# A change to a kernel

A Trainium2 kernel in raw Bass. Each change is traced through the code before it is run; then its result is given, and at the end why.

## The inputs

From the reference program:

~~~python
kernel_name = 'mk_gnn_resnorm_d1_gnn_r8_cb563f'
_drawn_inputs = setup_inputs
def setup_inputs(seed: int=0):
    np.random.seed(seed)
    _w = jnp.asarray
    def _rec_inputs():
        import jax
        import jax.numpy as jnp
        _gk = jax.random.key(seed)
        x = -0.0008691 + 1 * jax.random.normal(jax.random.fold_in(_gk, 1), (12500, 128), jnp.float32)
        _s = jax.random.randint(jax.random.fold_in(_gk, 2), (100000,), 0, 12500, jnp.int32)
        _d = jax.random.randint(jax.random.fold_in(_gk, 3), (100000,), 0, 12500, jnp.int32)
        _loop = jnp.arange(12500, dtype=jnp.int32)
        src = jnp.concatenate([_s, _d, _loop])
        dst = jnp.concatenate([_d, _s, _loop])
        _o = jnp.argsort(dst, stable=True)
        src = src[_o]
        dst = dst[_o]
        return (x, src, dst)
    x, src, dst = _rec_inputs()
    def _L0_gnn_setup():
        import jax, jax.numpy as jnp
        import numpy as np
        N_NODES = 1250
        N_EDGES = 80000
        D_IN = 128
        D_OUT = 128
        key = jax.random.key(seed)
        ks = jax.random.split(key, 8)
        x = jax.random.normal(ks[0], (N_NODES, D_IN), dtype=jnp.float32)
        edge_index = jax.random.randint(ks[1], (2, N_EDGES), 0, N_NODES, dtype=jnp.int64)
        batch = jnp.zeros((N_NODES,), dtype=jnp.int64)
        s_in = 1.0 / np.sqrt(D_IN)
        s_out = 1.0 / np.sqrt(D_OUT)
        W_lin = jax.random.uniform(ks[2], (D_OUT, D_IN), jnp.float32, -s_in, s_in)
        b_lin = jax.random.uniform(ks[3], (D_OUT,), jnp.float32, -s_in, s_in)
        W_gate = jax.random.uniform(ks[4], (1, D_IN), jnp.float32, -s_in, s_in)
        b_gate = jax.random.uniform(ks[5], (1,), jnp.float32, -s_in, s_in)
        W_out = jax.random.uniform(ks[6], (D_OUT, D_OUT), jnp.float32, -s_out, s_out)
        b_out = jax.random.uniform(ks[7], (D_OUT,), jnp.float32, -s_out, s_out)
        return {'x': x, 'edge_index': edge_index, 'batch': batch, 'W_lin': W_lin, 'b_lin': b_lin, 'W_gate': W_gate, 'b_gate': b_gate, 'W_out': W_out, 'b_out': b_out}
    _L0_gnn_all = _L0_gnn_setup()
    _L0_gnn_in = {k: v for k, v in _L0_gnn_all.items() if k in ('W_lin', 'b_lin', 'W_gate', 'b_gate', 'W_out', 'b_out')}
    del _L0_gnn_all
    return {'x': x, 'src': src, 'dst': dst, 'L0_gnn_W_lin': _L0_gnn_in['W_lin'], 'L0_gnn_b_lin': _L0_gnn_in['b_lin'], 'L0_gnn_W_gate': _L0_gnn_in['W_gate'], 'L0_gnn_b_gate': _L0_gnn_in['b_gate'], 'L0_gnn_W_out': _L0_gnn_in['W_out'], 'L0_gnn_b_out': _L0_gnn_in['b_out']}
def setup_inputs(seed=0):
    import zlib
    import numpy as np
    out = dict(_drawn_inputs(seed))
    spreads = {}
    factors = {}
    for name, (base, spread) in spreads.items():
        noise = np.random.default_rng([zlib.crc32(name.encode()), seed]).standard_normal(out[name].shape)
        drawn = base * np.exp(spread * noise) if base else spread * noise
        out[name] = jnp.asarray(drawn.astype(out[name].dtype))
    for name, factor in factors.items():
        out[name] = (out[name] * factor).astype(out[name].dtype)
    return out
~~~

## The kernel

This version passes the check below. Parts that the changes do not touch are left out, as marked.

~~~python
import numpy as np
import concourse.bass as bass
from concourse import mybir
from contextlib import ExitStack
F32 = mybir.dt.float32
BF16 = mybir.dt.bfloat16
I32 = mybir.dt.int32
ALU = mybir.AluOpType
ACT = mybir.ActivationFunctionType
AX = mybir.AxisListType
ENGINE = mybir.EngineType
P = 128
NODES, FEAT, EDGES = 12500, 128, 212500
BLOCKS = -(-NODES // P)
LAST_ROWS = NODES - (BLOCKS - 1) * P
DST_BITS, PLACE_BITS = 14, 8
BLOCK_SHIFT = DST_BITS + PLACE_BITS
KEY_BASE = 0x40000000
PAD_PLACE = 255
DST_MASK, PLACE_MASK = (1 << DST_BITS) - 1, (1 << PLACE_BITS) - 1
LAST_KEY = KEY_BASE | (BLOCKS - 1) << BLOCK_SHIFT | PAD_PLACE << DST_BITS
LOG_COLS, LOG_ROWS = 8, 7
BIG = 7
LOG_BIG = LOG_COLS + LOG_ROWS
LOG_KEYS = LOG_BIG + 3
BCOLS = 1 << LOG_COLS
COLS = BIG * BCOLS
KEYS = P * COLS
HALF = COLS // 2
BANK = 512
PARTS = [(0, 4), (4, 7)]
LAG = 2
MAIN_COLS = 1656
REST_ROWS, REST_COLS = 14, 38
PAD_AT = MAIN_COLS + REST_COLS
TAIL_ROWS = 16
LO, HI, HCOLS = 16, 7, 4
EDGE_COLS = 1696
HGROUPS = EDGE_COLS // HCOLS
T = 40
CHUNKS = 44
TILES = (EDGES + BLOCKS * (P - 1)) // P
BATCH = 4
NB = T // BATCH
EARLY = 4 * BATCH
WIDTH = FEAT + 1
ROW = FEAT + 2
NODE_ROWS, NODE_COLS = 125, 100
GATE_COLS = 10
NEG = -1.0e30
GB = 7
GROUPS = BLOCKS // GB
def check_shapes():
    assert P * MAIN_COLS + REST_ROWS * REST_COLS == EDGES and NODE_ROWS * NODE_COLS == NODES
    assert EARLY % BATCH == 0 and CHUNKS % 4 == 0 and (CHUNKS - 1) * T + EARLY < TILES <= CHUNKS * T and (CHUNKS + 1) * T * P < KEYS + TAIL_ROWS * P
    assert PAD_AT + BLOCKS <= COLS and PAD_AT <= EDGE_COLS <= COLS and PARTS[1][0] * BCOLS <= MAIN_COLS and HALF >= GB * FEAT and GB == 7
    assert LO * HI >= BLOCKS and BLOCKS % GB == 0 and GROUPS % 2 == 0
def as_float(bits):
    return float(np.array([bits], np.uint32).view(np.float32)[0])
def graph_attention(nc, x, src, dst, w_lin, b_lin, w_gate, b_gate, w_out, b_out, out):
    check_shapes()
    with ExitStack() as ctx:
        def sb(name, shape, dt=F32):
            return ctx.enter_context(nc.sbuf_tensor(name, shape, dt))
        def sem(name):
            return ctx.enter_context(nc.semaphore(name))
        table = nc.dram_tensor("node_table", (NODES, ROW), F32).ap()
        skeys = nc.dram_tensor("sorted_keys", (1 + KEYS + TAIL_ROWS * P,), I32).ap()
        rows_a, rows_b = sb("rows_a", [P, COLS]), sb("rows_b", [P, COLS])
        turn_a, turn_b = sb("turn_a", [P, COLS]), sb("turn_b", [P, COLS])
        src_i, dst_i = turn_a.ap().bitcast(I32), turn_b.ap().bitcast(I32)
        part_i = rows_b.ap().bitcast(I32)
        lohi_b = turn_b.ap().bitcast(BF16)
        nodes_sb = sb("nodes_sb", [P, 13000])
        node_rows = nodes_sb[0:NODE_ROWS, 0:NODE_COLS * ROW].rearrange("p (n f) -> p n f", f=ROW)
        sums = nodes_sb[:, 0:BLOCKS * WIDTH]
        arena = sb("arena", [P, 23 * EDGE_COLS // 2 + EDGE_COLS])
        onehot = arena[:, 0:23 * EDGE_COLS // 2].bitcast(BF16).rearrange("p (g c k) -> p g c k", c=LO + HI, k=HCOLS)
        part2_i = arena[:, 23 * EDGE_COLS // 2:23 * EDGE_COLS // 2 + EDGE_COLS].bitcast(I32)
        gathered_rows = [arena[:, k * T * ROW:(k + 1) * T * ROW].rearrange("p (t f) -> p t f", f=ROW) for k in range(2)]
        gate_prod = sb("gate_prod", [P, GATE_COLS, FEAT])
        gate_junk = sb("gate_junk", [P, FEAT])
        gate_sum = sb("gate_sum", [P, NODE_COLS])
        wg = sb("wg", [P, FEAT])
        bg = sb("bg", [P, 1])
        iota_i, iota_row = sb("iota_i", [P, P], I32), sb("iota_row", [P, P])
        part_idx_i, part_idx = sb("part_idx_i", [P, 1], I32), sb("part_idx", [P, 1])
        ident = sb("ident", [P, P])
# ... lines 89 to 131 left out
        def again(buf, k, width):
            return buf[:, k * HALF:k * HALF + GB * width].rearrange("p (c f) -> p c f", f=width)
        x_grp, y_grp, pooled = ([again(buf, k, FEAT) for k in range(2)] for buf in (rows_a, rows_b, turn_a))
        resid = [again(turn_b, k, FEAT) for k in range(2)]
        pooled_t = [arena[:, k * HALF:k * HALF + GB * P].rearrange("p (c f) -> p c f", f=P) for k in range(2)]
        free_at = 2 * T * ROW
        inv_den = arena[:, free_at:free_at + BLOCKS]
        ratio = arena[:, free_at + BLOCKS:free_at + 2 * BLOCKS]
        share = arena[:, free_at + 2 * BLOCKS:free_at + 8 * BLOCKS].rearrange("p (b k) -> p b k", k=6)
# ... lines 141 to 150 left out
        bank = [ctx.enter_context(nc.psum_tensor(f"bank{k}", [P, 512], F32)) for k in range(8)]
        hist_ps = bank[7][0:LO * HCOLS, 0:HI * HCOLS].rearrange("p (h k) -> p h k", k=HCOLS)
        count_ps = bank[6][:, 0:HI * LO]
        gate_rows = bank[4][0:T, 0:P]
        tile_block_ps, tile_pen_ps, tile_max_ps = bank[6][0:1, 256:256 + T], bank[6][0:1, 384:384 + T], bank[5][0:1, 128:128 + T]
        carry_ps = bank[5][0:T, 192:193]
        prep_ps = bank[6][:, 0:2 * T].rearrange("p (a t) -> p a t", a=2)
        expo_ps = bank[7][:, 0:2 * T].rearrange("p (a t) -> p a t", a=2)
        def tile_ps(slot):
            return bank[slot // 2][:, (slot % 2) * 256:(slot % 2) * 256 + WIDTH]
        src_loaded, dst_loaded, x_loaded, weights_loaded = sem("src_loaded"), sem("dst_loaded"), sem("x_loaded"), sem("weights_loaded")
        iotas_ready, consts_ready = sem("iotas_ready"), sem("consts_ready")
        prod_ready, prod_used, gates_ready, ones_ready = sem("prod_ready"), sem("prod_used"), sem("gates_ready"), sem("ones_ready")
        table_stored, keys_stored, zero_ready = sem("table_stored"), sem("keys_stored"), sem("zero_ready")
        onehots_ready, hist_ready, spread_ready, counts_ready = sem("onehots_ready"), sem("hist_ready"), sem("spread_ready"), sem("counts_ready")
        wo_turned, wo_copied, wc_ready, wc_copied = sem("wo_turned"), sem("wo_copied"), sem("wc_ready"), sem("wc_copied")
        bias_iota_ready, bias_split, bias_spread, bias_copied = sem("bias_iota_ready"), sem("bias_split"), sem("bias_spread"), sem("bias_copied")
# ... lines 168 to 173 left out
        rows_gathered = [sem(f"rows_gathered{k}") for k in range(2)]
        gather_buf_free, late_gathered = sem("gather_buf_free"), sem("late_gathered")
        gates_turned, run_max_done, tile_max_turned, carry_done, carry_turned = (
            sem("gates_turned"), sem("run_max_done"), sem("tile_max_turned"), sem("carry_done"), sem("carry_turned"))
# ... lines 178 to 195 left out
        def cols_of(g):
            return slice(PARTS[g][0] * BCOLS, PARTS[g][1] * BCOLS)
        def banks_of(k, back, g):
            lo, hi = PARTS[g][0] * BCOLS, PARTS[g][1] * BCOLS
            for n in range(2):
                at = lo + n * BANK
                yield bank[4 * back + 2 * g + n], at, min(BANK, hi - at), 4 * (k - LOG_COLS - 1) + 2 * back + n + 1
        def loop(engine, start, end):
            return nc.Fori(start, end, engines=[engine], hint_back_edge=True)
        block = ctx.enter_context(nc.Block())
        def group_of(a, g, parts):
            if parts == "whole":
                return a[bass.ds(g * GB * P, GB * P), :].rearrange("(c p) f -> p c f", p=P)
            if parts == "full":
                return a[g * GB * P:g * GB * P + (GB - 1) * P, :].rearrange("(c p) f -> p c f", p=P)
            return a[NODES - LAST_ROWS:NODES, :]
        @block.sync
        def _(sp):
            main, rest = slice(0, P * MAIN_COLS), slice(P * MAIN_COLS, EDGES)
            sp.dma_start(src_i[:, 0:MAIN_COLS], src[main].rearrange("(p n) -> p n", n=MAIN_COLS)).then_inc(src_loaded, 16)
            sp.wait_ge(blank_ready, 1)
            sp.dma_start(src_i[0:REST_ROWS, MAIN_COLS:PAD_AT], src[rest].rearrange("(p n) -> p n", n=REST_COLS)).then_inc(src_loaded, 16)
            sp.dma_start(dst_i[:, 0:MAIN_COLS], dst[main].rearrange("(p n) -> p n", n=MAIN_COLS)).then_inc(dst_loaded, 16)
            sp.dma_start(dst_i[0:REST_ROWS, MAIN_COLS:PAD_AT], dst[rest].rearrange("(p n) -> p n", n=REST_COLS)).then_inc(dst_loaded, 16)
            sp.dma_start(node_rows[:, :, 0:FEAT], x.rearrange("(p n) f -> p n f", n=NODE_COLS)).then_inc(x_loaded, 16)
            sp.wait_ge(gates_ready, 1)
            sp.wait_ge(ones_ready, 1)
            sp.dma_start(table.rearrange("(p n) f -> p n f", n=NODE_COLS), node_rows).then_inc(table_stored, 16)
            sp.wait_ge(zero_ready, 1)
            sp.dma_start(skeys[0:1].rearrange("(a n) -> a n", a=1), zero_key[:, :]).then_inc(keys_stored, 16)
            sp.dma_start(skeys[1 + KEYS:].rearrange("(p n) -> p n", n=P), iota_i[0:TAIL_ROWS, :]).then_inc(keys_stored, 16)
            def store_keys(g):
                sp.wait_ge(steps_done[g], all_steps)
                lo, hi = PARTS[g]
                sp.dma_start(skeys[1 + lo * P * BCOLS:1 + hi * P * BCOLS].rearrange("(b p c) -> p b c", p=P, c=BCOLS),
                             rows_a.ap().bitcast(I32)[:, cols_of(g)].rearrange("p (b c) -> p b c", c=BCOLS)).then_inc(part_stored[g], 16)
            def load_chunk(i, par):
                for shift in range(3):
                    sp.dma_start(k3[par][:, shift, :],
                                 skeys[bass.ds(i * (T * P) + shift, T * P)].rearrange("(t n) -> t n", n=P)).then_inc(k3_loaded[par], 16)
            store_keys(0)
            sp.wait_ge(keys_stored, 32)
            sp.wait_ge(part_stored[0], 16)
            load_chunk(0, 0)
# ... lines 240 to 247 left out
            load_chunk(CHUNKS - 1, 1)
            def load_x(g, par, last=False):
                if last:
                    sp.dma_start(x_grp[par][:, 0:GB - 1, :], group_of(x, g, "full")).then_inc(x_in[par], 16)
                    sp.dma_start(x_grp[par][0:LAST_ROWS, GB - 1, :], group_of(x, g, "rest")).then_inc(x_in[par], 16)
                else:
                    sp.dma_start(x_grp[par][:, :, :], group_of(x, g, "whole")).then_inc(x_in[par], 16)
            def store(g, par, last=False):
                sp.wait_ge(out_ready, g + 1)
                if last:
                    sp.dma_start(group_of(out, g, "full"), y_grp[par][:, 0:GB - 1, :]).then_inc(stored[par], 16)
                    sp.dma_start(group_of(out, g, "rest"), y_grp[par][0:LAST_ROWS, GB - 1, :]).then_inc(stored[par], 16)
                else:
                    sp.dma_start(group_of(out, g, "whole"), y_grp[par][:, :, :]).then_inc(stored[par], 16)
            def step(g, par, last=False):
                sp.wait_ge(y_used, g + 3)
                load_x(g + 2, par, last)
                store(g, par)
# ... lines 266 to 273 left out
            store(GROUPS - 1, 1, last=True)
            sp.wait_ge(stored[0], 16 * (GROUPS // 2))
            sp.wait_ge(stored[1], 16 * (GROUPS // 2 + 1))
            sp.wait_ge(table_stored, 16)
        @block.gpsimd
        def _(pool):
            pool.iota(iota_i[:, :], [[1, P]], base=0, channel_multiplier=0)
            pool.iota(part_idx_i[:, :], [[1, 1]], base=0, channel_multiplier=1)
            pool.iota(padkey_i[:, :], [[1, BLOCKS]], base=0, channel_multiplier=0)
            pool.iota(diag_i[:, :, :], [[-1, HCOLS], [-HCOLS, LO]], base=0, channel_multiplier=1)
            pool.drain().then_inc(iotas_ready, 1)
            pool.wait_ge(x_loaded, 16)
            pool.wait_ge(weights_loaded, 16 * 6)
            pool.memset(node_rows[:, :, FEAT:FEAT + 1], 1.0).then_inc(ones_ready, 1)
            for c in range(NODE_COLS // GATE_COLS):
                if c > 0:
                    pool.wait_ge(prod_used, c)
                pool.tensor_tensor(gate_prod[0:NODE_ROWS], node_rows[:, c * GATE_COLS:(c + 1) * GATE_COLS, 0:FEAT],
                                   wg[0:NODE_ROWS].unsqueeze(1).to_broadcast([NODE_ROWS, GATE_COLS, FEAT]),
                                   ALU.mult).then_inc(prod_ready, 1)
            pool.wait_ge(table_stored, 16)
            pool.memset(sums, 0.0).then_inc(sums_blank, 1)
            pool.wait_ge(hist_ready, 1)
            pool.iota(bias_at_i[:, :, :, :], [[-6, GB], [-1, 3], [1, 6 * GB]], base=0, channel_multiplier=-3)
            pool.drain().then_inc(bias_iota_ready, 1)
            def gather(par, tiles, gathered):
                for t in tiles:
                    pool.indirect_dma_start(out=gathered_rows[par][:, t, :], out_offset=None, in_=table[:, :],
                                            in_offset=bass.IndirectOffsetOnAxis(ap=gather_at[par][:, t:t + 1], axis=0)
                                            ).then_inc(gathered, 16)
            def gather_chunks(j, last=False):
                for c in range(4):
                    par = c % 2
                    pool.wait_ge(prep_copied, 4 * j + (c + 1))
                    pool.wait_ge(gather_buf_free, 4 * j + (c + 1))
                    pool.nop(nofuse=True)
                    early = EARLY if last and c == 3 else T
                    gather(par, range(early), rows_gathered[par])
                    gather(par, range(early, TILES - (CHUNKS - 1) * T if last and c == 3 else T), late_gathered)
            with loop(ENGINE.Pool, 0, CHUNKS // 4 - 1) as j:
                gather_chunks(j)
            gather_chunks(CHUNKS // 4 - 1, last=True)
            def pool_group(g, par):
                if not (isinstance(g, int) and g < 2):
                    pool.wait_ge(pooled_turned, g - 1)
                here = sums[:, bass.ds(g * GB * WIDTH, GB * WIDTH)].rearrange("p (c w) -> p c w", w=WIDTH)
                pool.tensor_tensor(pooled[par][:, :, :], here[:, :, 0:FEAT],
                                   inv_den[:, bass.ds(g * GB, GB)].unsqueeze(2).to_broadcast([P, GB, FEAT]),
                                   ALU.mult).then_inc(pooled_ready, 1)
            pool.wait_ge(dens_ready, 1)
            pool_group(0, 0)
            pool_group(1, 1)
            with loop(ENGINE.Pool, 1, GROUPS // 2) as j:
                pool_group(2 * j, 0)
                pool_group(2 * j + 1, 1)
        @block.scalar
        def _(act):
            act.dma_start(wg[:, :], w_gate.partition_broadcast(P)).then_inc(weights_loaded, 16)
            act.dma_start(bg[:, :], b_gate.rearrange("(a n) -> a n", a=1).partition_broadcast(P)).then_inc(weights_loaded, 16)
            act.dma_start(wl_sb[:, :], w_lin).then_inc(weights_loaded, 16)
            act.dma_start(wo_sb[:, :], w_out).then_inc(weights_loaded, 16)
            act.dma_start(bl_col[:, :], b_lin.rearrange("(n a) -> n a", a=1)).then_inc(weights_loaded, 16)
            act.dma_start(bias2[1:2, :], b_out.rearrange("(a n) -> a n", a=1)).then_inc(weights_loaded, 16)
            act.wait_ge(wo_turned, 1)
            act.activation(wo_t[:, :], bank[4][:, 0:P], ACT.Copy).then_inc(wo_copied, 1)
            act.wait_ge(wc_ready, 1)
            act.activation(wc_t[:, :], bank[5][:, 0:P], ACT.Copy)
            act.activation(bias2[0:1, :], bank[5][0:1, P:2 * P], ACT.Copy).then_inc(wc_copied, 1)
            act.wait_ge(weights_loaded, 16 * 6)
            for c in range(NODE_COLS // GATE_COLS):
                act.wait_ge(prod_ready, c + 1)
                for n in range(GATE_COLS):
                    at = c * GATE_COLS + n
                    last = act.activation(gate_junk[0:NODE_ROWS], gate_prod[0:NODE_ROWS, n, :], ACT.Copy,
                                          accum_out=gate_sum[0:NODE_ROWS, at:at + 1])
                    act.drain()
                act.drain().then_inc(prod_used, 1)
            act.activation(node_rows[:, :, FEAT + 1], gate_sum[0:NODE_ROWS, :], ACT.Identity,
                           bias=bg[0:NODE_ROWS, 0:1]).then_inc(gates_ready, 1)
            for k, back, g, _ in turning:
                into = rows_a if back else turn_a
                for ps, at, n, filled in banks_of(k, back, g):
                    act.wait_ge(turned[g], filled)
                    act.activation(into[:, at:at + n], ps[:, 0:n], ACT.Copy).then_inc(turn_copied[g], 1)
            def copy_prep(i, par):
                act.wait_ge(prep_turned, i + 1)
                act.activation(gather_at[par][:, :], prep_ps[:, 0, :], ACT.Copy)
                act.activation(place_t[par][:, :], prep_ps[:, 1, :], ACT.Copy)
                act.activation(offs[par][:, :], tile_block_ps, ACT.Copy)
                act.activation(tile_pen[par][:, :], tile_pen_ps, ACT.Copy)
                act.drain().then_inc(prep_copied, 1)
            def weigh(i, par, tiles=slice(0, T)):
                act.wait_ge(expo_turned, i + 1)
                act.activation(weights[par][:, :, tiles], expo_ps[:, :, tiles], ACT.Exp).then_inc(weights_ready, 1)
            copy_prep(0, 0)
            act.wait_ge(bias_spread, 1)
            for c, n in ((0, 4), (4, GB - 4)):
                last = act.activation(bias_of[:, c:c + n, :], bank[c // 4][0:6 * GB, 0:n * P].rearrange("p (c f) -> p c f", f=P), ACT.Copy)
            last.then_inc(bias_copied, 1)
            with loop(ENGINE.Activation, 0, CHUNKS // 2 - 1) as j:
                for par in range(2):
# ... lines 375 to 380 left out
            def copy_pooled(g, par):
                act.wait_ge(pooled_turned, g + 1)
                for c, n in ((0, 4), (4, GB - 4)):
                    act.activation(pooled_t[par][:, c:c + n, :], bank[2 * par + c // 4][:, 0:n * P].rearrange("p (c f) -> p c f", f=P), ACT.Copy)
                act.activation(share_t[par][:, :], bank[2 * par + 1][0:6 * GB, 3 * P:], ACT.Copy)
                act.drain().then_inc(pooled_copied, 1)
            def take_root(g, par):
                act.wait_ge(var_ready, g + 1)
                act.activation(std[par][:, :], mean_var[par][:, :, 1], ACT.Sqrt, bias=eps_col[:, 0:1]).then_inc(std_ready, 1)
# ... lines 390 to 402 left out
            def step(g, par, stores, more=True):
                take_root(g, par)
                if more:
                    copy_pooled(g + 2, par)
                normalise(g, par, stores)
# ... lines 408 to 415 left out
        def _(pe):
# ... lines 417 to 432 left out
            for k, back, g, steps in turning:
# ... lines 434 to 438 left out
                for ps, at, n, _ in banks_of(k, back, g):
                    for q in range(0, n, P):
                        last = pe.transpose(ps[:, q:q + P], from_[:, at + q:at + q + P], ident[:, :])
                    last.then_inc(turned[g], 1)
            pe.drain().then_inc(gather_buf_free, 2)
            def turn_prep(i):
                pe.wait_ge(prep_done, i + 1)
                if not (isinstance(i, int) and i == 0):
                    pe.wait_ge(prep_copied, i)
                pe.nop(nofuse=True)
                pe.transpose(prep_ps[:, 0, :], dst_f[:, :], ident[0:T, 0:T])
                pe.transpose(prep_ps[:, 1, :], place_f[:, :], ident[0:T, 0:T])
                pe.transpose(tile_block_ps, sums_at[:, :], ident[0:T, 0:T])
            def turn_pen(i, par):
                pe.transpose(tile_pen_ps, pen_tile[par][:, P - 1:P], ident[0:T, 0:T]).then_inc(prep_turned, 1)
            turn_prep(0)
            turn_pen(0, 0)
            pe.wait_ge(bias_split, 1)
            for c in range(GB):
                for k in range(3):
                    last = pe.matmul(bank[c // 4][0:6 * GB, (c % 4) * P:(c % 4 + 1) * P], lhsT=bias_at[:, c, k, :],
                                     rhs=bias_parts[:, k, :], start=k == 0, stop=k == 2)
            last.then_inc(bias_spread, 1)
            pe.wait_ge(bias_copied, 1)
            def turn_softmax(i, par, n=T):
                pe.nop(nofuse=True)
                pe.transpose(gate_rows[0:n], gathered_rows[par][:, 0:n, FEAT + 1], ident[:, :]).then_inc(gates_turned, 1)
                pe.wait_ge(run_max_done, i + 1)
                pe.nop(nofuse=True)
                pe.transpose(tile_max_ps[:, 0:n], run_max[0:n, P - 1:P], ident[0:n, 0:n]).then_inc(tile_max_turned, 1)
                pe.wait_ge(carry_done, i + 1)
                pe.nop(nofuse=True)
                pe.transpose(carry_ps[0:n], carry[0:1, 0:n], ident[0:1, 0:1]).then_inc(carry_turned, 1)
                pe.wait_ge(expo_done, i + 1)
                pe.nop(nofuse=True)
                pe.transpose(expo_ps[:, 0, 0:n], expo[0:n, 0, :], ident[0:n, 0:n])
                pe.transpose(expo_ps[:, 1, 0:n], expo[0:n, 1, :], ident[0:n, 0:n]).then_inc(expo_turned, 1)
            def sum_tiles(i, par, batches):
                for b in batches:
                    pe.wait_ge(spread_done, i * NB + (b + 1))
                    pe.wait_ge(sums_added, i * T + (b + 1) * BATCH)
                    for u in range(BATCH):
                        slot = (b % 2) * BATCH + u
                        last = pe.matmul(tile_ps(slot), lhsT=spread[:, slot, :],
                                         rhs=gathered_rows[par][:, b * BATCH + u, 0:WIDTH], start=True, stop=True)
                    last.then_inc(tiles_summed, 1)
            with loop(ENGINE.PE, 0, CHUNKS // 2 - 1) as j:
                for par in range(2):
                    i = 2 * j + par
                    turn_prep(i + 1)
                    turn_pen(i + 1, 1 - par)
                    pe.wait_ge(rows_gathered[par], 16 * T * j + 16 * T)
                    turn_softmax(i, par)
                    sum_tiles(i, par, range(NB))
                    pe.drain().then_inc(gather_buf_free, 1)
            turn_prep(CHUNKS - 1)
            turn_pen(CHUNKS - 1, 1)
            pe.wait_ge(rows_gathered[0], 16 * T * (CHUNKS // 2))
            turn_softmax(CHUNKS - 2, 0)
            sum_tiles(CHUNKS - 2, 0, range(NB))
            pe.wait_ge(rows_gathered[1], 16 * T * (CHUNKS // 2 - 1) + 16 * EARLY)
            turn_softmax(CHUNKS - 1, 1, EARLY)
            sum_tiles(CHUNKS - 1, 1, range(EARLY // BATCH))
            pe.wait_ge(late_gathered, 16 * (TILES - (CHUNKS - 1) * T - EARLY))
            turn_softmax(CHUNKS, 1)
            sum_tiles(CHUNKS - 1, 1, range(EARLY // BATCH, NB))
            def turn_pooled(g, par):
                pe.wait_ge(pooled_ready, g + 1)
                if g >= 2:
                    pe.wait_ge(pooled_copied, g - 1)
                for c in range(GB):
                    pe.transpose(bank[2 * par + c // 4][:, (c % 4) * P:(c % 4 + 1) * P], pooled[par][:, c, :], ident[:, :])
                if g == 0:
                    pe.wait_ge(share_ready, 1)
                pe.transpose(bank[2 * par + 1][0:6 * GB, 3 * P:], share[:, g * GB:(g + 1) * GB, :].rearrange("p c k -> p (c k)"),
                             ident[:, :]).then_inc(pooled_turned, 1)
            def project(g, par):
                pe.wait_ge(pooled_copied, g + 1)
                pe.wait_ge(y_used, g + 1)
                for c in range(GB):
                    to = bank[4 + 2 * par + c // 4][:, (c % 4) * P:(c % 4 + 1) * P]
                    pe.matmul(to, lhsT=pooled_t[par][:, c, :], rhs=wc_t[:, :], start=True, stop=False)
                    last = pe.matmul(to, lhsT=share_t[par][:, :], rhs=bias_of[:, c, :], start=False, stop=True)
                last.then_inc(y_ready, 1)
            turn_pooled(0, 0)
            turn_pooled(1, 1)
# ... lines 525 to 529 left out
        def _(dve):
            dve.memset(zero_key[:, :], 0).then_inc(zero_ready, 1)
            dve.memset(turn_a[:, MAIN_COLS:EDGE_COLS], as_float(0x7FFF0000))
            dve.memset(turn_b[:, MAIN_COLS:EDGE_COLS], 0.0)
# ... lines 534 to 579 left out
            def prepare(i, j_uses, par):
                dve.wait_ge(k3_loaded[par], j_uses * 48 + 48)
                own = k3[par][:, 1, :]
                dve.tensor_scalar(node_i[:, :, :], k3[par][:, :, :], DST_BITS, None, ALU.logical_shift_right)
                dve.tensor_scalar(dst_r[:, :], own, DST_MASK, None, ALU.bitwise_and)
                dve.tensor_scalar(place_r[:, :], own, DST_BITS, PLACE_MASK, ALU.logical_shift_right, ALU.bitwise_and)
                dve.tensor_scalar(prev_place_i[:, :], k3[par][:, 0, 0:1], DST_BITS, PLACE_MASK, ALU.logical_shift_right, ALU.bitwise_and)
                dve.tensor_scalar(block_i[:, :], k3[par][:, 1, 0:1], BLOCK_SHIFT, 127, ALU.logical_shift_right, ALU.bitwise_and)
                dve.drain().then_inc(k3_used, 1)
                if not (isinstance(i, int) and i == 0):
                    dve.wait_ge(prep_turned, i)
                dve.tensor_copy(node_f[:, :, :], node_i[:, :, :])
                dve.tensor_copy(dst_f[:, :], dst_r[:, :])
                dve.tensor_copy(place_f[:, :], place_r[:, :])
                dve.tensor_copy(prev_place[par][:, :], prev_place_i[:, :])
                dve.tensor_scalar(sums_at[:, :], block_i[:, :], float(WIDTH), None, ALU.mult)
                dve.drain()
                dve.tensor_scalar(pen_tile[par][:, :], node_f[:, 1, :], node_f[:, 0, 0:1], NEG, ALU.not_equal, ALU.mult)
                dve.tensor_tensor(differs[:, :, :], node_f[:, 1:2, :].to_broadcast([T, 2, P]), node_f[:, 0:3:2, :], ALU.not_equal)
                dve.drain()
                dve.tensor_scalar(pen[par][:, :, :], differs[:, :, :], NEG, None, ALU.mult)
                dve.tensor_scalar(goes_on[par][:, :], pen_tile[par][:, 0:1], 0.0, None, ALU.is_equal)
                dve.drain().then_inc(prep_done, 1)
            rows, turns = (rows_a, rows_b), (turn_a, turn_b)
            done = [0, 0]
            def after_last(g):
                if done[g]:
                    dve.wait_ge(steps_done[g], done[g])
            def step_ends(g, ins):
                ins.then_inc(steps_done[g], 1)
                done[g] += 1
            def exchange_mirrored(g, a, b, k):
                va, vb = (v[:, cols_of(g)].rearrange("p (a t j) -> p a t j", t=2, j=1 << (k - 1)) for v in (a, b))
                after_last(g)
                dve.tensor_tensor(vb[:, :, 0, :], va[:, :, 0, :], va[:, :, 1, ::-1], ALU.min)
                step_ends(g, dve.tensor_tensor(vb[:, :, 1, :], va[:, :, 0, ::-1], va[:, :, 1, :], ALU.max))
            def exchange(g, a, b, s):
                va, vb = (v[:, cols_of(g)].rearrange("p (a t j) -> p a t j", t=2, j=1 << s) for v in (a, b))
                after_last(g)
                dve.tensor_tensor(vb[:, :, 0, :], va[:, :, 0, :], va[:, :, 1, :], ALU.min)
                step_ends(g, dve.tensor_tensor(vb[:, :, 1, :], va[:, :, 0, :], va[:, :, 1, :], ALU.max))
# ... lines 621 to 632 left out
            def sign_of(k, n):
                return 1 if k == LOG_KEYS or n >> (k - LOG_BIG) & 1 else -1
# ... lines 635 to 649 left out
            def short_phases(g):
                n = 0
                for k in range(1, LOG_COLS):
                    for s in reversed(range(k)):
                        if s == k - 1:
                            exchange_mirrored(g, rows[n % 2], rows[1 - n % 2], k)
                        else:
                            exchange(g, rows[n % 2], rows[1 - n % 2], s)
                        n += 1
                assert n % 2 == 0
            def sort_step(g, k, kind, n):
                if kind == "signs":
                    set_signs(g, k)
                elif kind == "big":
                    exchange_big(g, rows[n % 2], rows[1 - n % 2], k - LOG_BIG - 1 - n)
                elif kind == "turned":
                    if n == 0:
                        dve.wait_ge(turn_copied[g], 4 * (k - LOG_COLS - 1) + 2)
                    exchange(g, turns[n % 2], turns[1 - n % 2], min(k - LOG_COLS, LOG_ROWS) - 1 - n)
                else:
                    if n == 0 and k > LOG_COLS:
                        dve.wait_ge(turn_copied[g], 4 * (k - LOG_COLS - 1) + 4)
                    if k == LOG_COLS and n == 0:
                        exchange_mirrored(g, rows[0], rows[1], k)
                    else:
                        exchange(g, rows[n % 2], rows[1 - n % 2], LOG_COLS - 1 - n)
            def by_turns(steps, lag):
                for n in range(len(steps) + lag):
                    if n < len(steps):
                        sort_step(0, *steps[n])
                    if n >= lag:
                        sort_step(1, *steps[n - lag])
# ... lines 682 to 700 left out
            def kinds(k, lengths):
                return [(k, kind, n) for kind, length in lengths for n in range(length)]
            def in_rows(k):
                return kinds(k, (("rows", LOG_COLS),)) + kinds(k + 1, (("signs", 1), ("big", max(0, k + 1 - LOG_BIG))))
# ... lines 705 to 728 left out
                sort_step(1, *step)
            assert done == [all_steps, all_steps]
            dve.wait_ge(sums_blank, 1)
            dve.drain().then_inc(sums_added, 2 * BATCH)
            def softmax(i, par, n=T):
                dve.wait_ge(gates_turned, i + 1)
                dve.tensor_tensor_scan(run_max[0:n, :], pen[par][0:n, 0, :], gate_rows[0:n], NEG, ALU.add, ALU.max)
                dve.drain().then_inc(run_max_done, 1)
                dve.wait_ge(tile_max_turned, i + 1)
                dve.tensor_tensor_scan(carry[0:1, 1:n + 1], tile_pen[par][:, 0:n], tile_max_ps[:, 0:n], carry[0:1, 0:1], ALU.add, ALU.max)
                dve.drain().then_inc(carry_done, 1)
                dve.wait_ge(carry_turned, i + 1)
                dve.tensor_copy(carry_col[0:n, :], carry_ps[0:n])
                if n == T:
                    dve.tensor_copy(carry[0:1, 0:1], carry[0:1, T:T + 1])
                dve.drain()
                dve.scalar_tensor_tensor(run_max2[0:n, :], pen_tile[par][0:n, :], carry_col[0:n, 0:1], run_max[0:n, :], ALU.add, ALU.max)
                dve.drain()
                dve.tensor_tensor_scan(seg_max[0:n, ::-1], pen[par][0:n, 1, ::-1], run_max2[0:n, ::-1], NEG, ALU.add, ALU.max)
                dve.drain()
                dve.tensor_tensor(expo[0:n, 0, :], gate_rows[0:n], seg_max[0:n, :], ALU.subtract)
                dve.scalar_tensor_tensor(drop[0:n, :], carry_col[0:n, :], seg_max[0:n, 0:1], goes_on[par][0:n, :], ALU.subtract, ALU.mult)
                dve.drain()
                dve.tensor_scalar(expo[0:n, 1, :], iota_row[0:n, :], prev_place[par][0:n, 0:1], drop[0:n, 0:1], ALU.is_equal, ALU.mult)
                dve.drain().then_inc(expo_done, 1)
            def spread_tile(par, t, slot):
                return dve.tensor_scalar(spread[:, slot, :], iota_row[:, :], place_t[par][:, t:t + 1],
                                         weights[par][:, 0, t:t + 1], ALU.is_equal, ALU.mult)
            def add_tile(i, par, t, slot, at_col):
                here = sums[:, bass.ds(at_col, WIDTH)]
                dve.wait_ge(sums_added, i * T + (t + 2 * BATCH))
                dve.scalar_tensor_tensor(here, here, weights[par][:, 1, t:t + 1], tile_ps(slot), ALU.mult, ALU.add).then_inc(sums_added, 1)
            dve.wait_ge(bias_iota_ready, 1)
            dve.tensor_scalar(bias_at[:, :, :, :], bias_at_i[:, :, :, :], 0.0, None, ALU.is_equal)
# ... lines 763 to 775 left out
            def add_tiles(i, softmaxes, par, batches):
                dve.wait_ge(weights_ready, softmaxes)
                dve.wait_ge(prep_copied, i + 1)
                dve.nop(nofuse=True)
                at_cols = {}
                first, end = batches[0], batches[-1] + 1
                for b in range(first, end + 2):
                    if b < end and (b - first) % 2 == 0:
                        n = min(2, end - b) * BATCH
                        got = nc.values_load_multi_w_load_instructions(
                            offs[par][0:1, b * BATCH:b * BATCH + n], engines=[mybir.EngineType.DVE], min_val=0,
                            max_val=(BLOCKS - 1) * WIDTH, skip_runtime_bounds_check_because="a block times the width")[1]
                        at_cols.update({b * BATCH + k: got[k] for k in range(n)})
                    if b >= first + 2:
                        dve.wait_ge(tiles_summed, i * NB + (b - 1))
                    for u in range(BATCH):
                        slot = (b % 2) * BATCH + u
                        if b < end:
                            ins = spread_tile(par, b * BATCH + u, slot)
                            if u == BATCH - 1:
                                ins.then_inc(spread_done, 1)
                        if b >= first + 2:
                            t = (b - 2) * BATCH + u
                            add_tile(i, par, t, slot, at_cols[t])
            with loop(ENGINE.DVE, 0, CHUNKS // 2 - 1) as j:
                for par in range(2):
                    i = 2 * j + par
                    prepare(i + 1, j + par, 1 - par)
                    softmax(i, par)
                    add_tiles(i, i + 1, par, range(NB))
            prepare(CHUNKS - 1, CHUNKS // 2 - 1, 1)
            softmax(CHUNKS - 2, 0)
            add_tiles(CHUNKS - 2, CHUNKS - 1, 0, range(NB))
            softmax(CHUNKS - 1, 1, EARLY)
            add_tiles(CHUNKS - 1, CHUNKS, 1, range(EARLY // BATCH))
            softmax(CHUNKS, 1)
            add_tiles(CHUNKS - 1, CHUNKS + 1, 1, range(EARLY // BATCH, NB))
            dve.drain()
            dens = sums.rearrange("p (b w) -> p b w", w=WIDTH)[:, :, FEAT]
# ... lines 815 to 822 left out
            dve.drain().then_inc(y_used, 2)
            def add_x(g, par, x_count, peeled=None):
                dve.wait_ge(x_in[par], x_count)
                dve.wait_ge(y_ready, g + 1)
                for c, n in ((0, 4), (4, GB - 4)):
                    if peeled != "first":
                        dve.wait_ge(normalised, 2 * g - 3 + c // 4)
                    ps = bank[4 + 2 * par + c // 4][:, 0:n * P].rearrange("p (c f) -> p c f", f=P)
                    dve.tensor_tensor(resid[par][:, c:c + n, :], ps, x_grp[par][:, c:c + n, :], ALU.add)
                dve.drain().then_inc(y_used, 1)
            def measure(g, par):
                for c in range(GB):
                    dve.bn_stats(stats[:, c, :], resid[par][:, c, :])
                dve.drain()
                for c in range(GB):
                    dve.bn_aggr(mean_var[par][:, c, :], stats[:, c, :])
                dve.drain().then_inc(var_ready, 1)
            def scale_and_shift(g, par):
                dve.wait_ge(std_ready, g + 1)
                dve.reciprocal(inv_std[par][:, :], std[par][:, :])
                dve.drain()
                dve.scalar_tensor_tensor(shift[par][:, :], mean_var[par][:, :, 0], -1.0, inv_std[par][:, :], ALU.mult, ALU.mult)
                dve.drain().then_inc(norm_ready, 1)
            def step(g, par, x_count, peeled=None):
                add_x(g, par, x_count, peeled)
                if not (isinstance(g, int) and g == 0):
                    scale_and_shift(g - 1, 1 - par)
                measure(g, par)
# ... lines 851 to 858 left out
_INS = ['x', 'src', 'dst', 'L0_gnn_W_lin', 'L0_gnn_b_lin', 'L0_gnn_W_gate', 'L0_gnn_b_gate', 'L0_gnn_W_out', 'L0_gnn_b_out']
def kernel(**inputs):
# ... lines 861 to 864 left out
    for name in _INS:
        a = np.ascontiguousarray(inputs[name])
        arrays[f"in_{name}"] = a
        args.append(nc.dram_tensor(f"in_{name}", a.shape, mybir.dt.from_np(a.dtype), kind="ExternalInput").ap())
    out = nc.dram_tensor("out_0", (NODES, FEAT), F32, kind="ExternalOutput").ap()
# ... lines 870 to 873 left out
~~~

## The check

Each version is built for the chip and then run in the instruction-level simulator with its race detector on. The run must end, and the outputs must be finite and agree with the reference within bounds. A version can fail by a data race, a semaphore race, a deadlock, NaN or inf, wrong values, a read of memory that it has not written, or a refusal by the build. The simulator fills memory that was never written with NaN and refuses most reads of bytes that still belong to an earlier tile.

## Change 1, to the kernel above

~~~diff
--- before.py
+++ after.py
@@ -44,14 +44,11 @@
 NB = T // BATCH
 EARLY = 4 * BATCH
 WIDTH = FEAT + 1
-ROW = FEAT + 2
-NODE_ROWS, NODE_COLS = 125, 100
-GATE_COLS = 10
 NEG = -1.0e30
 GB = 7
 GROUPS = BLOCKS // GB
 def check_shapes():
-    assert P * MAIN_COLS + REST_ROWS * REST_COLS == EDGES and NODE_ROWS * NODE_COLS == NODES
+    assert P * MAIN_COLS + REST_ROWS * REST_COLS == EDGES
     assert EARLY % BATCH == 0 and CHUNKS % 4 == 0 and (CHUNKS - 1) * T + EARLY < TILES <= CHUNKS * T and (CHUNKS + 1) * T * P < KEYS + TAIL_ROWS * P
     assert PAD_AT + BLOCKS <= COLS and PAD_AT <= EDGE_COLS <= COLS and PARTS[1][0] * BCOLS <= MAIN_COLS and HALF >= GB * FEAT and GB == 7
     assert LO * HI >= BLOCKS and BLOCKS % GB == 0 and GROUPS % 2 == 0
@@ -64,23 +61,19 @@
             return ctx.enter_context(nc.sbuf_tensor(name, shape, dt))
         def sem(name):
             return ctx.enter_context(nc.semaphore(name))
-        table = nc.dram_tensor("node_table", (NODES, ROW), F32).ap()
         skeys = nc.dram_tensor("sorted_keys", (1 + KEYS + TAIL_ROWS * P,), I32).ap()
         rows_a, rows_b = sb("rows_a", [P, COLS]), sb("rows_b", [P, COLS])
         turn_a, turn_b = sb("turn_a", [P, COLS]), sb("turn_b", [P, COLS])
         src_i, dst_i = turn_a.ap().bitcast(I32), turn_b.ap().bitcast(I32)
         part_i = rows_b.ap().bitcast(I32)
         lohi_b = turn_b.ap().bitcast(BF16)
-        nodes_sb = sb("nodes_sb", [P, 13000])
-        node_rows = nodes_sb[0:NODE_ROWS, 0:NODE_COLS * ROW].rearrange("p (n f) -> p n f", f=ROW)
-        sums = nodes_sb[:, 0:BLOCKS * WIDTH]
+        sums = sb("sums", [P, BLOCKS * WIDTH]).ap()
         arena = sb("arena", [P, 23 * EDGE_COLS // 2 + EDGE_COLS])
         onehot = arena[:, 0:23 * EDGE_COLS // 2].bitcast(BF16).rearrange("p (g c k) -> p g c k", c=LO + HI, k=HCOLS)
         part2_i = arena[:, 23 * EDGE_COLS // 2:23 * EDGE_COLS // 2 + EDGE_COLS].bitcast(I32)
-        gathered_rows = [arena[:, k * T * ROW:(k + 1) * T * ROW].rearrange("p (t f) -> p t f", f=ROW) for k in range(2)]
-        gate_prod = sb("gate_prod", [P, GATE_COLS, FEAT])
-        gate_junk = sb("gate_junk", [P, FEAT])
-        gate_sum = sb("gate_sum", [P, NODE_COLS])
+        gathered_rows = [arena[:, k * T * WIDTH:(k + 1) * T * WIDTH].rearrange("p (t f) -> p t f", f=WIDTH) for k in range(2)]
+        gate_terms = arena[:, 14000:14000 + T * WIDTH].rearrange("p (t f) -> p t f", f=WIDTH)
+        gates = sb("gates", [P, T])
         wg = sb("wg", [P, FEAT])
         bg = sb("bg", [P, 1])
         iota_i, iota_row = sb("iota_i", [P, P], I32), sb("iota_row", [P, P])
@@ -134,7 +127,7 @@
         x_grp, y_grp, pooled = ([again(buf, k, FEAT) for k in range(2)] for buf in (rows_a, rows_b, turn_a))
         resid = [again(turn_b, k, FEAT) for k in range(2)]
         pooled_t = [arena[:, k * HALF:k * HALF + GB * P].rearrange("p (c f) -> p c f", f=P) for k in range(2)]
-        free_at = 2 * T * ROW
+        free_at = 2 * T * WIDTH
         inv_den = arena[:, free_at:free_at + BLOCKS]
         ratio = arena[:, free_at + BLOCKS:free_at + 2 * BLOCKS]
         share = arena[:, free_at + 2 * BLOCKS:free_at + 8 * BLOCKS].rearrange("p (b k) -> p b k", k=6)
@@ -151,17 +144,17 @@
         bank = [ctx.enter_context(nc.psum_tensor(f"bank{k}", [P, 512], F32)) for k in range(8)]
         hist_ps = bank[7][0:LO * HCOLS, 0:HI * HCOLS].rearrange("p (h k) -> p h k", k=HCOLS)
         count_ps = bank[6][:, 0:HI * LO]
-        gate_rows = bank[4][0:T, 0:P]
+        gate_rows, wg_ps = bank[4][0:T, 0:P], bank[4][:, 256:256 + FEAT]
         tile_block_ps, tile_pen_ps, tile_max_ps = bank[6][0:1, 256:256 + T], bank[6][0:1, 384:384 + T], bank[5][0:1, 128:128 + T]
         carry_ps = bank[5][0:T, 192:193]
         prep_ps = bank[6][:, 0:2 * T].rearrange("p (a t) -> p a t", a=2)
         expo_ps = bank[7][:, 0:2 * T].rearrange("p (a t) -> p a t", a=2)
         def tile_ps(slot):
             return bank[slot // 2][:, (slot % 2) * 256:(slot % 2) * 256 + WIDTH]
-        src_loaded, dst_loaded, x_loaded, weights_loaded = sem("src_loaded"), sem("dst_loaded"), sem("x_loaded"), sem("weights_loaded")
+        src_loaded, dst_loaded, weights_loaded = sem("src_loaded"), sem("dst_loaded"), sem("weights_loaded")
         iotas_ready, consts_ready = sem("iotas_ready"), sem("consts_ready")
-        prod_ready, prod_used, gates_ready, ones_ready = sem("prod_ready"), sem("prod_used"), sem("gates_ready"), sem("ones_ready")
-        table_stored, keys_stored, zero_ready = sem("table_stored"), sem("keys_stored"), sem("zero_ready")
+        gates_found, ones_ready, bias_placed = sem("gates_found"), sem("ones_ready"), sem("bias_placed")
+        keys_stored, zero_ready = sem("keys_stored"), sem("zero_ready")
         onehots_ready, hist_ready, spread_ready, counts_ready = sem("onehots_ready"), sem("hist_ready"), sem("spread_ready"), sem("counts_ready")
         wo_turned, wo_copied, wc_ready, wc_copied = sem("wo_turned"), sem("wo_copied"), sem("wc_ready"), sem("wc_copied")
         bias_iota_ready, bias_split, bias_spread, bias_copied = sem("bias_iota_ready"), sem("bias_split"), sem("bias_spread"), sem("bias_copied")
@@ -217,12 +210,9 @@
             sp.dma_start(src_i[0:REST_ROWS, MAIN_COLS:PAD_AT], src[rest].rearrange("(p n) -> p n", n=REST_COLS)).then_inc(src_loaded, 16)
             sp.dma_start(dst_i[:, 0:MAIN_COLS], dst[main].rearrange("(p n) -> p n", n=MAIN_COLS)).then_inc(dst_loaded, 16)
             sp.dma_start(dst_i[0:REST_ROWS, MAIN_COLS:PAD_AT], dst[rest].rearrange("(p n) -> p n", n=REST_COLS)).then_inc(dst_loaded, 16)
-            sp.dma_start(node_rows[:, :, 0:FEAT], x.rearrange("(p n) f -> p n f", n=NODE_COLS)).then_inc(x_loaded, 16)
-            sp.wait_ge(gates_ready, 1)
-            sp.wait_ge(ones_ready, 1)
-            sp.dma_start(table.rearrange("(p n) f -> p n f", n=NODE_COLS), node_rows).then_inc(table_stored, 16)
             sp.wait_ge(zero_ready, 1)
             sp.dma_start(skeys[0:1].rearrange("(a n) -> a n", a=1), zero_key[:, :]).then_inc(keys_stored, 16)
+            sp.wait_ge(iotas_ready, 1)
             sp.dma_start(skeys[1 + KEYS:].rearrange("(p n) -> p n", n=P), iota_i[0:TAIL_ROWS, :]).then_inc(keys_stored, 16)
             def store_keys(g):
                 sp.wait_ge(steps_done[g], all_steps)
@@ -274,7 +264,6 @@
             store(GROUPS - 1, 1, last=True)
             sp.wait_ge(stored[0], 16 * (GROUPS // 2))
             sp.wait_ge(stored[1], 16 * (GROUPS // 2 + 1))
-            sp.wait_ge(table_stored, 16)
         @block.gpsimd
         def _(pool):
             pool.iota(iota_i[:, :], [[1, P]], base=0, channel_multiplier=0)
@@ -282,23 +271,16 @@
             pool.iota(padkey_i[:, :], [[1, BLOCKS]], base=0, channel_multiplier=0)
             pool.iota(diag_i[:, :, :], [[-1, HCOLS], [-HCOLS, LO]], base=0, channel_multiplier=1)
             pool.drain().then_inc(iotas_ready, 1)
-            pool.wait_ge(x_loaded, 16)
-            pool.wait_ge(weights_loaded, 16 * 6)
-            pool.memset(node_rows[:, :, FEAT:FEAT + 1], 1.0).then_inc(ones_ready, 1)
-            for c in range(NODE_COLS // GATE_COLS):
-                if c > 0:
-                    pool.wait_ge(prod_used, c)
-                pool.tensor_tensor(gate_prod[0:NODE_ROWS], node_rows[:, c * GATE_COLS:(c + 1) * GATE_COLS, 0:FEAT],
-                                   wg[0:NODE_ROWS].unsqueeze(1).to_broadcast([NODE_ROWS, GATE_COLS, FEAT]),
-                                   ALU.mult).then_inc(prod_ready, 1)
-            pool.wait_ge(table_stored, 16)
             pool.memset(sums, 0.0).then_inc(sums_blank, 1)
             pool.wait_ge(hist_ready, 1)
+            for par in range(2):
+                pool.memset(gathered_rows[par][:, :, FEAT:WIDTH], 1.0)
+            pool.drain().then_inc(ones_ready, 1)
             pool.iota(bias_at_i[:, :, :, :], [[-6, GB], [-1, 3], [1, 6 * GB]], base=0, channel_multiplier=-3)
             pool.drain().then_inc(bias_iota_ready, 1)
             def gather(par, tiles, gathered):
                 for t in tiles:
-                    pool.indirect_dma_start(out=gathered_rows[par][:, t, :], out_offset=None, in_=table[:, :],
+                    pool.indirect_dma_start(out=gathered_rows[par][:, t, 0:FEAT], out_offset=None, in_=x[:, :],
                                             in_offset=bass.IndirectOffsetOnAxis(ap=gather_at[par][:, t:t + 1], axis=0)
                                             ).then_inc(gathered, 16)
             def gather_chunks(j, last=False):
@@ -340,16 +322,8 @@
             act.activation(wc_t[:, :], bank[5][:, 0:P], ACT.Copy)
             act.activation(bias2[0:1, :], bank[5][0:1, P:2 * P], ACT.Copy).then_inc(wc_copied, 1)
             act.wait_ge(weights_loaded, 16 * 6)
-            for c in range(NODE_COLS // GATE_COLS):
-                act.wait_ge(prod_ready, c + 1)
-                for n in range(GATE_COLS):
-                    at = c * GATE_COLS + n
-                    last = act.activation(gate_junk[0:NODE_ROWS], gate_prod[0:NODE_ROWS, n, :], ACT.Copy,
-                                          accum_out=gate_sum[0:NODE_ROWS, at:at + 1])
-                    act.drain()
-                act.drain().then_inc(prod_used, 1)
-            act.activation(node_rows[:, :, FEAT + 1], gate_sum[0:NODE_ROWS, :], ACT.Identity,
-                           bias=bg[0:NODE_ROWS, 0:1]).then_inc(gates_ready, 1)
+            act.wait_ge(hist_ready, 1)
+            act.activation(gate_terms[:, :, FEAT], bg[:, 0:1].to_broadcast([P, T]), ACT.Copy).then_inc(bias_placed, 1)
             for k, back, g, _ in turning:
                 into = rows_a if back else turn_a
                 for ps, at, n, filled in banks_of(k, back, g):
@@ -460,9 +434,11 @@
                                      rhs=bias_parts[:, k, :], start=k == 0, stop=k == 2)
             last.then_inc(bias_spread, 1)
             pe.wait_ge(bias_copied, 1)
+            pe.wait_ge(ones_ready, 1)
             def turn_softmax(i, par, n=T):
+                pe.wait_ge(gates_found, i + 1)
                 pe.nop(nofuse=True)
-                pe.transpose(gate_rows[0:n], gathered_rows[par][:, 0:n, FEAT + 1], ident[:, :]).then_inc(gates_turned, 1)
+                pe.transpose(gate_rows[0:n], gates[:, 0:n], ident[:, :]).then_inc(gates_turned, 1)
                 pe.wait_ge(run_max_done, i + 1)
                 pe.nop(nofuse=True)
                 pe.transpose(tile_max_ps[:, 0:n], run_max[0:n, P - 1:P], ident[0:n, 0:n]).then_inc(tile_max_turned, 1)
@@ -487,19 +463,15 @@
                     i = 2 * j + par
                     turn_prep(i + 1)
                     turn_pen(i + 1, 1 - par)
-                    pe.wait_ge(rows_gathered[par], 16 * T * j + 16 * T)
                     turn_softmax(i, par)
                     sum_tiles(i, par, range(NB))
                     pe.drain().then_inc(gather_buf_free, 1)
             turn_prep(CHUNKS - 1)
             turn_pen(CHUNKS - 1, 1)
-            pe.wait_ge(rows_gathered[0], 16 * T * (CHUNKS // 2))
             turn_softmax(CHUNKS - 2, 0)
             sum_tiles(CHUNKS - 2, 0, range(NB))
-            pe.wait_ge(rows_gathered[1], 16 * T * (CHUNKS // 2 - 1) + 16 * EARLY)
             turn_softmax(CHUNKS - 1, 1, EARLY)
             sum_tiles(CHUNKS - 1, 1, range(EARLY // BATCH))
-            pe.wait_ge(late_gathered, 16 * (TILES - (CHUNKS - 1) * T - EARLY))
             turn_softmax(CHUNKS, 1)
             sum_tiles(CHUNKS - 1, 1, range(EARLY // BATCH, NB))
             def turn_pooled(g, par):
@@ -729,7 +701,16 @@
                 sort_step(1, *step)
             assert done == [all_steps, all_steps]
             dve.wait_ge(sums_blank, 1)
+            dve.wait_ge(bias_placed, 1)
+            dve.wait_ge(weights_loaded, 16 * 6)
+            dve.tensor_copy(wg_ps, wg[:, :])
             dve.drain().then_inc(sums_added, 2 * BATCH)
+            def find_gates(par, at, n):
+                dve.tensor_tensor(gate_terms[:, at:at + n, 0:FEAT], gathered_rows[par][:, at:at + n, 0:FEAT],
+                                  wg_ps.unsqueeze(1).to_broadcast([P, n, FEAT]), ALU.mult)
+                dve.drain()
+                dve.tensor_reduce(gates[:, at:at + n], gate_terms[:, at:at + n, :], AX.X, ALU.add)
+                dve.drain().then_inc(gates_found, 1)
             def softmax(i, par, n=T):
                 dve.wait_ge(gates_turned, i + 1)
                 dve.tensor_tensor_scan(run_max[0:n, :], pen[par][0:n, 0, :], gate_rows[0:n], NEG, ALU.add, ALU.max)
@@ -801,13 +782,21 @@
                 for par in range(2):
                     i = 2 * j + par
                     prepare(i + 1, j + par, 1 - par)
+                    dve.wait_ge(rows_gathered[par], 16 * T * j + 16 * T)
+                    find_gates(par, 0, T)
                     softmax(i, par)
                     add_tiles(i, i + 1, par, range(NB))
             prepare(CHUNKS - 1, CHUNKS // 2 - 1, 1)
+            dve.wait_ge(rows_gathered[0], 16 * T * (CHUNKS // 2))
+            find_gates(0, 0, T)
             softmax(CHUNKS - 2, 0)
             add_tiles(CHUNKS - 2, CHUNKS - 1, 0, range(NB))
+            dve.wait_ge(rows_gathered[1], 16 * T * (CHUNKS // 2 - 1) + 16 * EARLY)
+            find_gates(1, 0, EARLY)
             softmax(CHUNKS - 1, 1, EARLY)
             add_tiles(CHUNKS - 1, CHUNKS, 1, range(EARLY // BATCH))
+            dve.wait_ge(late_gathered, 16 * (TILES - (CHUNKS - 1) * T - EARLY))
+            find_gates(1, EARLY, T - EARLY)
             softmax(CHUNKS, 1)
             add_tiles(CHUNKS - 1, CHUNKS + 1, 1, range(EARLY // BATCH, NB))
             dve.drain()
~~~

### Trace

1. The hunks in order.
- Constants: `ROW`, `NODE_ROWS`, `NODE_COLS`, `GATE_COLS` go, with one assert clause.
- Buffers: `table`, `nodes_sb`, `gate_prod`, `gate_junk`, `gate_sum` go; `sums` becomes its own tensor; `gathered_rows` gets row width `WIDTH` = 129; new `gate_terms` at `arena` column 14000; new `gates` [128, 40].
- `free_at` becomes `2 * T * WIDTH`.
- PSUM: new `wg_ps` in `bank[4]`, columns 256 to 383. Semaphores: new `gates_found`, `bias_placed`.
- SP: node load and table store go; new `wait_ge(iotas_ready, 1)`.
- Pool: ones memset into `gathered_rows`; gather reads `x` into `0:FEAT`.
- ACT: writes `bg` into `gate_terms[:, :, FEAT]`.
- PE: waits `ones_ready`, `gates_found`; transposes `gates`; gather waits go.
- DVE: fills `wg_ps`; `find_gates`; takes over the gather waits.

2. Do the `arena` ranges overlap? Width is 23·1696/2 + 1696 = 21200 columns. `gathered_rows` covers 0 to 10319. `free_at` = 10320, and `share` ends at 10320 + 784 = 11104. `gate_terms` covers 14000 to 19159. These are disjoint and in range; views in lines 141 to 150 are left out. SBUF shrinks overall.

3. `gate_terms` and `gathered_rows` both lie over `onehot` (0 to 19503). The Pool memsets and the ACT write each follow `wait_ge(hist_ready, 1)`. The increment of `hist_ready` is left out. `bias_placed` is needed by DVE only after the sort, and the ACT write comes before the sort's copies, so the printed lines show no cycle.

4. Removed waits. SP lost `gates_ready` and `ones_ready`, which ordered its read of `iota_i` after the Pool iota; the new `iotas_ready` wait restores that edge. Pool's `memset(sums, 0.0)` no longer needs `table_stored`, since `sums` aliases nothing. The ones columns and the gathered columns `0:FEAT` are disjoint bytes, and `pool.drain().then_inc(ones_ready, 1)` precedes the first gather on that queue. PE reads the ones only after `wait_ge(ones_ready, 1)`.

5. `wg_ps`, first write. The sort uses `bank[4 * back + 2 * g + n]`, so `bank[4]` serves back = 1, g = 0. DVE's sort steps wait on `turn_copied[g]`, which follows ACT's reads, and `tensor_copy(wg_ps, wg)` comes after `assert done == [all_steps, all_steps]`. The bias matmuls use banks 0 and 1. The write is fp32, legal for VectorE. The drain after it orders it before `find_gates`.

6. `wg_ps` against `gate_rows`, same bank. The Trainium skill, "PSUM — Partial Sum Buffer", warns that two engines on one bank and quadrant collide even at different columns, and that VectorE may take one tensor input from PSUM. In `find_gates` only `wg_ps` is in PSUM. Chunk 0: DVE reads `wg_ps`, drains, increments `gates_found` to 1; PE waits for 1 and writes `gate_rows`. Chunk 21: DVE passed `wait_ge(gates_turned, 21)` in `softmax(20)` before `find_gates`, so PE's earlier write is complete; PE's next needs `gates_found` 22. The transpose clears written-bits, not data, so `wg_ps` survives. The bank is always handed over by a semaphore.

7. `gates` reuse and counts. DVE's rewrite for chunk i+1 follows `wait_ge(gates_turned, i + 1)`, attached to the transpose that reads `gates`. `find_gates` runs 42 times in the loop and three times after, 45 in all; the last PE wait is `turn_softmax(CHUNKS, 1)`, value 45. In the tail, `find_gates(1, EARLY, 24)` writes columns 16 to 39 after `gates_turned` 44, and columns 0 to 15 remain from the earlier call. Counts agree.

8. Gather waits on DVE. j = 0: `rows_gathered[0]` ≥ 640, forty DMAs of 16. j = 20, par 1: 13440, chunk 41, the 21st odd chunk. Tail: 14080 for chunk 42; 13440 + 256 = 13696 for the early 16 tiles. Can a later chunk's increments meet the wait? Chunk i+2's gathers need `gather_buf_free` ≥ i+3, given after PE's `sum_tiles(i)`, which follows `gates_found` i+1, which follows the DVE wait. That same chain protects DVE's read of `gathered_rows` from the next gather, and gives PE's matmuls their order after the gather.

9. Deadlock? Chunk i's gather needs `prep_copied` i+1, from `copy_prep(i)` after `prep_turned` i+1, after `prepare(i)`, which DVE issues before its wait for chunk i. `prepare(i + 1)` needs `prep_turned` i+1, which PE gives one chunk earlier. No printed wait depends on a later `gates_found`.

10. The last chunk's tile count. `TILES` = (212500 + 98·127) // 128 = 224946 // 128 = 1757. (CHUNKS−1)·T = 1720, so chunk 43 gathers tiles 0 to 36; `late_gathered` reaches 16·21 = 336. `find_gates(1, 16, 24)` reads tiles 16 to 39 of `gathered_rows[1]`. Tiles 37 to 39 hold chunk 41's rows, written and finite, and their ones columns were set once. No unwritten byte is read.

11. Values. The reduce runs over all 129 columns: 128 products plus `bg`, which equals the old `gate_sum` plus bias. `gate_terms[:, :, FEAT]` is never overwritten by the product, which writes `0:FEAT`. The old `table` row for node p·100+n was `x` row p·100+n, so the same `gather_at` index picks the same row of `x`. The matmul's `0:WIDTH` still sees features and a one.

12. Operand sizes. ACT's input is a zero-step broadcast [128, 40] and its output steps 129 elements; both stay inside a partition. The product has 40·128 = 5120 free elements, reading `wg_ps` with a zero step, so its address span is 128 columns of one bank; the Trainium skill gives no element limit for such a VectorE read. The gather destination is a contiguous 512-byte run per partition, matching a row of `x`.

13. Neighbours on DVE. `find_gates` follows the drain in `prepare`, drains between product and reduce, and drains before the increment. In the tail it follows `add_tiles`, which touches neither `gates` nor `gate_terms`. The previous reduce's read of `gate_terms` ended at its drain. On Pool, the two memsets touch different columns. Does `bank[4]` get reused later? `project` writes it after `y_used`, incremented after the last `find_gates`.

14. Weighing. No printed line gives a race, a short count or an unwritten read. The riskiest new access is DVE's read of `wg_ps` in the bank PE writes `gate_rows` into, closed by `pe.wait_ge(gates_found, i + 1)` one way and `dve.wait_ge(gates_turned, i + 1)` the other. Remaining doubt lies in the broadcast PSUM operand at build time and in the left-out `arena` views and `hist_ready` increment. The forecast is a pass.

Verdict before the run: it passes the check (chance of passing: 77 in 100).

### Result

The version passed the check. It also gave the right result on a Trainium2 chip.

## Why change 1 passed

A near version failed with a data race:

~~~text
RaceCondition: Single-core race (core 0)
READ(iota_i) without proper synchronization with prior op WRITE(iota_i) which is Pool instruction #6, but this READ is only synchronized with Pool instructions through #4. The current op is SDMA packets on HWDGE queue of SP (qSPDynamicHW) engines 0,1,2,3,4,5,6,7,8,9,10,11,12,13,14,15 (#5 on engine 0).
Prior Instruction I-196 :  PL Iota out=[dt.int32@iota_i_set:[[128, 128], [1, 128]]] pattern=[[1, 128]] base=0 channel_multiplier=0 
[cut]
~~~

From that version to this one:

~~~diff
--- before.py
+++ after.py
@@ -213,4 +213,5 @@
             sp.wait_ge(zero_ready, 1)
             sp.dma_start(skeys[0:1].rearrange("(a n) -> a n", a=1), zero_key[:, :]).then_inc(keys_stored, 16)
+            sp.wait_ge(iotas_ready, 1)
             sp.dma_start(skeys[1 + KEYS:].rearrange("(p n) -> p n", n=P), iota_i[0:TAIL_ROWS, :]).then_inc(keys_stored, 16)
             def store_keys(g):
~~~

The weakest place was an ordering that the old code gave only by accident. SP's DMA reads `iota_i[0:TAIL_ROWS, :]` into the tail of `skeys`, and Pool's first `iota` writes `iota_i`. In the earlier kernel the edge came from `sp.wait_ge(ones_ready, 1)`: Pool raised `ones_ready` on a memset issued after `pool.drain().then_inc(iotas_ready, 1)`. The change deletes that wait together with the node table. What remains in front of the DMA is `blank_ready`, whose increment is not printed, and `zero_ready`, which DVE raises.

The near version stopped there. Its message names the pair: "READ(iota_i)" by SDMA packets on `qSPDynamicHW` against "WRITE(iota_i)", the Pool `Iota` I-196. The added `sp.wait_ge(iotas_ready, 1)` closes it, because that increment sits on the drain after the four iotas.

The rule comes from the message and from the Trainium skill, "DMA: Bandwidth & Descriptors": DMA engines do not wait on semaphores, so the issuing sequencer must wait for the producer before it dispatches. On a chip the near version could store stale keys in the tail (not run).

The other new hazard, `wg_ps` sharing `bank[4]` with `gate_rows`, is handed over by `gates_found` and `gates_turned`. This version's chip run gave the right result.

The trace in hindsight. The forecast was right. Step 4 decided it: it listed the removed SP waits and saw that `iotas_ready` restores the order on `iota_i`, the pair the near version's message names. Step 14 ranked `wg_ps` above it as the riskiest access. Step 3 rested on the left-out increment of `hist_ready`, step 2 on left-out views, step 5 partly on the left-out end of the sort, and step 9 on ACT's left-out loop body. The result settles the doubts of steps 12 and 14: the broadcast PSUM operand builds and runs correctly on the chip, and the detector found no race on the `arena` views.

To carry over. When a block of raw Bass is deleted, list each wait that goes with it and check which later reads on that engine, DMA sources among them, were ordered only through that wait. Each such read needs another order after its producer, such as a wait on the producer's semaphore or on one raised by an engine that has waited for it, as PE's wait on `gates_found` does here.
